# A change to a kernel

A Trainium2 kernel in raw Bass. Each change is traced through the code before it is run; then its result is given, and at the end why.

## The inputs

From the reference program:

~~~python
kernel_name = 'mk_gnn_preln_d4_gnn_r16_37f8c3'
~~~

The reference program's inputs, by name, type and shape:

~~~text
x: float32 [3125, 64]
src: int32 [103125]
dst: int32 [103125]
edge_attr_32: float32 [103125, 32]
edge_attr_64: float32 [103125, 64]
edge_weight: float32 [103125]
edge_weight_n2: float32 [103125]
L0_gnn_W: float32 [64, 64]
L0_gnn_b: float32 [64]
L0_gnn_deg_coeff: float32 [2]
L0_gnn_coeff_param: float32 [3]
L0_gnn_scale_param: float32 [1]
L1_gnn_We: float32 [32, 64]
L1_gnn_be: float32 [64]
L1_gnn_W1: float32 [64, 64]
L1_gnn_b1: float32 [64]
L1_gnn_W2: float32 [64, 64]
L1_gnn_b2: float32 [64]
L1_gnn_eps_gin: float32 []
L1_gnn_gamma: float32 [64]
L1_gnn_beta: float32 [64]
L2_gnn_node_ln_w: float32 [64]
L2_gnn_node_ln_b: float32 [64]
L2_gnn_node_W: float32 [32, 64]
L2_gnn_node_b: float32 [32]
L2_gnn_edge_ln_w: float32 [64]
L2_gnn_edge_ln_b: float32 [64]
L2_gnn_edge_W: float32 [32, 64]
L2_gnn_edge_b: float32 [32]
L2_gnn_red_ln_w: float32 [64]
L2_gnn_red_ln_b: float32 [64]
L2_gnn_red_W: float32 [64, 64]
L2_gnn_red_b: float32 [64]
L3_gnn_W_l: float32 [64, 384]
L3_gnn_W_r: float32 [64, 384]
L3_gnn_att: float32 [6, 64]
L3_gnn_bias: float32 [64]
~~~

## The kernel

This version passes the check below. Parts that the changes do not touch are left out, as marked.

~~~python
import numpy as np
from contextlib import ExitStack, contextmanager
import concourse.bass as bass
from concourse import mybir
F32 = mybir.dt.float32
I32 = mybir.dt.int32
F16 = mybir.dt.float16
BF16 = mybir.dt.bfloat16
ALU = mybir.AluOpType
ACT = mybir.ActivationFunctionType
AX = mybir.AxisListType.X
DVE = mybir.EngineType.DVE
SP = mybir.EngineType.SP
# ... lines 14 to 17 left out
B = 8
# ... lines 19 to 25 left out
TAKEN = GROUP - 1
# ... lines 27 to 30 left out
PB = 2 * B
# ... lines 32 to 47 left out
class Ctx:
# ... lines 49 to 56 left out
    def sem(self, name):
        self.used.append(self.nc.alloc_semaphore(self.phase + name))
        return self.used[-1]
    def sems(self, *names):
        return [self.sem(n) for n in names]
# ... lines 62 to 70 left out
    pass
class Chain:
    def __init__(self, engine, sem):
        self.engine, self.sem, self.count = engine, sem, 0
    def __call__(self, ins):
        self.count += 1
        ins.then_inc(self.sem, 1)
        self.engine.wait_ge(self.sem, self.count)
def pairs(engine, body):
    body(0, False)
    with engine.Fori(1, PAIRS - 1) as t:
        body(t, False)
    body(PAIRS - 1, True)
def by_parity(engine, body):
    for t in (0, 1, 2):
        body(t, t % 2, t // 2)
    with engine.Fori(1, PAIRS // 2 - 1) as u:
        body(2 * u + 1, 1, u)
        body(2 * u + 2, 0, u + 1)
    for t in (PAIRS - 2, PAIRS - 1):
        body(t, t % 2, t // 2)
def by_groups(engine, body):
    body(0)
    with engine.Fori(1, GROUPS // 2 - 1) as u:
        body(u)
    body(GROUPS // 2 - 1)
def live(n):
    return not isinstance(n, int) or n < USED
def batch_starts(nc, k, engine, n):
    return nc.values_load_multi_w_load_instructions(
        k.dst_i[0:1, bass.ds(n * B, B)], [engine], min_val=0, max_val=N,
        skip_runtime_bounds_check_because="dst is a node's number, 0 to N - 1, or N in the padding")[1]
def empty(last, h):
    return last and h >= USED - (BATCHES - 2)
def used_batch(t, h):
    return not empty(not more(t, 1), h)
def behind_one(t, q, m, h):
    return (t, 1, q, m) if h == 0 else (t + 1, 0, 1 - q, m + q)
def live_group(t, m, b):
    return not isinstance(t, int) or GROUP * (m + (b == TAKEN)) + TAKEN < USED
def rounds(b):
    return (USED - b + 3) // 4
def tiles_of(t):
    return min(2 * B, -(-E // P) - t * 2 * B) if isinstance(t, int) else 2 * B
def more(t, ahead):
    return not isinstance(t, int) or t + ahead < PAIRS
def ends_apart(engine, body):
    body(0, True, False)
    with engine.Fori(1, PAIRS - 1) as t:
        body(t, False, False)
    body(PAIRS - 1, False, True)
def wait_past(engine, sem, value):
    if not isinstance(value, int) or value > 0:
        engine.wait_ge(sem, value)
def over(ap, n):
    return ap.unsqueeze(2).to_broadcast([ap.shape[0], ap.shape[1], n])
def rows_over(ap, n):
    return ap.unsqueeze(1).to_broadcast([ap.shape[0], n, ap.shape[1]])
def tiles3(ap, a=B):
    return ap.rearrange("p (a b) -> p a b", a=a)
def setup(nc, k, ins):
    with Ctx(nc, "setup_") as c:
        loaded, chain_s, pool_s, act_s, z_ready, soft_ready, done, x_loaded = c.sems(
            "params_loaded", "dve_step", "pool_step", "act_step",
            "softplus_arg_ready", "softplus_parts_ready", "fold_in_psum", "x_loaded")
        zero_ready, zero_stored, run_ready, run_stored, blocks_ready = c.sems(
            "zeros_ready", "zeros_stored", "src_numbers_ready", "src_numbers_stored", "blocks_cleared")
        hT_ready, hTs_ready, wh_ready, wh_copied, nsq_ready, nrm_ready, table_stored, h_ready, ident_ready, folds_ready, cleared, rows_ready = c.sems(
            "hT_in_psum", "hT_ready", "wh_in_psum", "wh_copied", "norm_square_ready", "norm_ready", "table_stored",
            "h_ready", "ident_ready", "fold_factors_ready", "sums_cleared",
            "node_row_ready")
        nsq = c.sb("nsq", [P, NB])
        hT = c.sb("h_t", [D + 1, NPAD])
        ps = c.ps("node_ps", [P, 7 * 512])
        fold = c.ps("fold_ps", [P, 512])
        chunks = [range(b, min(NB, b + 4)) for b in range(0, NB, 4)]
        banks = [range(b, min(NB, b + 8)) for b in range(0, NB, 8)]
        wh_ps = tiles3(ps[:, 0:NB * D], NB)
        def cols(blocks):
            return slice(blocks[0] * P, (blocks[-1] + 1) * P)
        def rows(blocks):
            return slice(blocks[0], blocks[-1] + 1)
        zeros = c.sb("zeros", [H * B, P])
        w2 = c.sb("deg_v", [P, TILES])
        norm = Norm(c, k)
        run_i = c.sb("src_run_i", [P, TILES], I32)
        run_h = c.sb("src_run_h", [P, TILES], F16)
        half_h = c.sb("src_in_half", [P, TILES], F16)
        side_h = c.sb("src_side", [P, 2, TILES], F16)
        half_ready = c.sem("src_halves_ready")
# ... lines 161 to 167 left out
        loads = [
            (k.vectors[:, :], ins["vectors"].partition_broadcast(P)),
            (k.src_i[:, :], ins["src_t"]), (k.dst_i[:, :], ins["dst_t"]),
# ... lines 171 to 188 left out
        with nc.Block() as block:
# ... lines 190 to 280 left out
            def _(dve):
# ... lines 282 to 292 left out
                dve.sem_inc(ident_ready, 1)
# ... lines 294 to 332 left out
                dve.sem_inc(folds_ready, 1)
# ... lines 334 to 623 left out
def node3(nc, k):
    with Ctx(nc, "node3_") as c:
# ... lines 626 to 630 left out
        with nc.Block() as block:
# ... lines 632 to 643 left out
            def _(dve):
# ... lines 645 to 656 left out
                dve.sem_inc(h_ready, 1)
# ... lines 658 to 733 left out
class Gather:
    def __init__(self, c, k, table, slot, free, buffers=4):
        self.k, self.table, self.slot, self.free, self.buffers = k, table, slot, free, buffers
        self.idx = [c.sb(f"gather_idx{b}", [P, B], I32) for b in range(4)]
        self.gate = c.sem("pool_gate")
        self.idx_loaded = [c.sem(f"idx_loaded{b}") for b in range(4)]
        self.gathered = [c.sem(f"gathered{b}") for b in range(4)]
    def load(self, sp, t, h, q, m):
# ... lines 742 to 744 left out
        wait_past(sp, self.gathered[b], B * 16 * m)
        sp.dma_start(self.idx[b][:, :], self.k.src_t[:, bass.ds(t * 2 * B + h * B, B)]
                     ).then_inc(self.idx_loaded[b], 16)
    def gather(self, nc, pool, t, h, q, m, kept=None):
# ... lines 749 to 751 left out
        pool.wait_ge(self.idx_loaded[b], 16 * (m + 1))
# ... lines 753 to 755 left out
        pool.sem_inc(self.gate, 1)
        for j in range(B):
            nc.gpsimd.indirect_dma_start(
                self.slot(b, j), None, self.table[:, :],
                bass.IndirectOffsetOnAxis(ap=self.idx[b][:, j:j + 1], axis=0)).then_inc(self.gathered[b], 16)
    def first(self, nc, pool, h):
        pool.wait_ge(self.idx_loaded[h], 16)
        for j in range(B):
            nc.gpsimd.indirect_dma_start(
                self.slot(h, j), None, self.table[:, :],
                bass.IndirectOffsetOnAxis(ap=self.idx[h][:, j:j + 1], axis=0)).then_inc(self.gathered[h], 16)
    def loop(self, nc, pool, kept=None, begun=False):
        def body(t, q, m):
            if begun and isinstance(t, int) and t == 0:
                return
            for h in (0, 1):
                if used_batch(t, h):
                    self.gather(nc, pool, t, h, q, m, kept)
        by_parity(pool, body)
def window_starts(nc, k, engine, t, h):
    return nc.values_load_multi_w_load_instructions(
        k.dst_i[0:1, bass.ds(t * 2 * B + h * B, B)], [engine], min_val=0, max_val=N,
        skip_runtime_bounds_check_because="dst is a node's number, 0 to N - 1, or N in the padding")[1]
def onehot(dve, k, out, t, h, row):
    a = row.shape[1]
    own = k.dst_rel[:, bass.ds(t * 2 * B + h * B, B)].unsqueeze(2).unsqueeze(3)
    return dve.tensor_tensor(out.rearrange("p b (a w) -> p b a w", a=a), own.to_broadcast([P, B, a, P // a]),
                             row.unsqueeze(1).to_broadcast([P, B, a, P // a]), ALU.is_equal)
def sums_by_block(k, acc, half):
    at = slice(half * D, (half + 1) * D)
    to = k.sums_t[at, :].rearrange("p (b q) -> p q b", q=P)
    flat = acc[at, :, :].rearrange("p a b -> p (a b)")
    n, end = half * MID, (half + 1) * MID
    while n < end:
        q, b = divmod(n, NB)
        whole = (end - n) // NB if b == 0 else 0
        size = whole * NB if whole else min(NB - b, end - n)
        piece = flat[:, n - half * MID:n - half * MID + size]
        if whole:
            yield to[:, q:q + whole, :], size, piece.rearrange("p (q b) -> p q b", b=NB)
        else:
            yield to[:, q, b:b + size], size, piece
        n += size
def edge0(nc, k):
    BY_ACT = (3, 7, 11, 15)
    BY_DVE = tuple(j for j in range(PB) if j not in BY_ACT)
    NA, NV = len(BY_ACT), len(BY_DVE)
    RING_A, RING_V = 2, 8
    PARTS = ((0, 6), (6, 11), (11, PB))
    CHUNKS = [(o, min(512, MID - o)) for o in range(0, MID, 512)]
    with Ctx(nc, "edge0_") as c:
        idx = [c.sb(f"gather_idx{q}", [P, PB], I32) for q in (0, 1)]
        g = [c.sb(f"src_rows{q}", [P, PB, WH]) for q in (0, 1)]
        win = [c.sb(f"window{q}", [P, PB, WH]) for q in (0, 1)]
        drow = [c.sb(f"dst_row{h}", [P, ROWS], I32) for h in (0, 1)]
        oht = [c.sb(f"onehot_t{h}", [P, ROWS]) for h in (0, 1)]
        wcs = [c.sb(f"dst_rows{q}", [P, PB, WH]) for q in (0, 1)]
        col = [c.sb(f"src_col{q}", [P, PB]) for q in (0, 1)]
        mag = [c.sb(f"magnitude{q}", [P, PB]) for q in (0, 1)]
        neg = [c.sb(f"minus_magnitude{q}", [P, PB]) for q in (0, 1)]
        halves = [c.sb(f"halves{q}", [P, PB, 2, 2, D], F16) for q in (0, 1)]
        v = c.sb("weighted", [P, PB, 2, D])
        ring_v = [c.sb(f"onehot_src{r}", [P, MID], BF16) for r in range(RING_V)]
        ring_a = [c.sb(f"onehot_src_act{r}", [P, MID], BF16) for r in range(RING_A)]
        away = c.sb("distance", [P, MID], F16)
        prod = k.local[:, 0:PB, :]
        s = c.sb("small", [P, 12, PB])
        by_half = c.sb("scale_by_half", [P, PB, 2])
        wc_ps = c.ps("dst_rows_ps", [P, 512])
        acc = c.ps("sums_ps", [P, 4, 512])
        idx_loaded = [c.sem(f"idx_loaded{q}") for q in (0, 1)]
        gathered = [c.sem(f"gathered{q}") for q in (0, 1)]
        rows_loaded = [c.sem(f"rows_loaded{h}") for h in (0, 1)]
        win_loaded = [c.sem(f"window_loaded{q}") for q in (0, 1)]
        (oht_ready, wc_ready, wc_read, hi_ready, lo_ready, hot_v, hot_a, used_v, used_a, away_done,
         all_summed, copied) = c.sems(
            "onehot_t_ready", "dst_rows_in_psum", "dst_rows_read", "hi_ready", "lo_ready",
            "onehot_src_ready", "onehot_src_act_ready", "onehot_src_used", "onehot_src_act_used",
            "distance_done", "all_summed", "sums_copied")
        (prod_done, dot_done, norms_done, col_done, floor_done, recip_done, sim_done, pos_done, neg_done,
         signed_done, size_done, mag_done, minus_done, lift_done, scale_done, part_done, split_done, v_done) = c.sems(
            "prod_done", "dot_done", "norms_done", "col_done", "floor_done", "recip_done", "sim_done",
            "pos_done", "neg_done", "signed_done", "size_done", "mag_done", "minus_magnitude_done",
            "lift_done", "scale_done", "upper_half_done", "scale_split", "v_done")
        gate = c.sem("pool_gate")
        def parts_of(n):
            return wc_ps[:, 0:n * WH].rearrange("p (b d) -> p b d", d=WH)
        def slot_v(q, j):
            return ring_v[(NV * q + BY_DVE.index(j)) % RING_V]
        def slot_a(j):
            return ring_a[BY_ACT.index(j) % RING_A]
# ... lines 847 to 861 stand in the diff
                by_parity(sp, body)
            @block.gpsimd
            def _(pool):
                def body(t, q, m):
                    pool.wait_ge(idx_loaded[q], 16 * (m + 1))
                    wait_past(pool, prod_done, t - 1)
# ... lines 868 to 873 stand in the diff
                by_parity(pool, body)
            @block.tensor
            def _(pe):
                def expand(t, q, m, part):
                    a, b = PARTS[part]
                    pe.wait_ge(win_loaded[q], 16 * PB * (m + 1))
                    pe.wait_ge(oht_ready, 2 * t + 1 + (b > B))
                    wait_past(pe, wc_read, 3 * t + part)
                    out = parts_of(b - a)
                    for j in range(a, b):
                        mm = pe.matmul(out[:, j - a, :], oht[j // B][:, j % B * P:(j % B + 1) * P],
                                       win[q][:, j, :], start=True, stop=True)
                    mm.then_inc(wc_ready, 1)
                def add_up(t, q, j):
                    if j in BY_ACT:
                        a = BY_ACT.index(j)
                        pe.wait_ge(hot_a, NA * t + a + 1)
                        hot, used = slot_a(j), used_a
                    else:
                        pe.wait_ge(hot_v, NV * t + BY_DVE.index(j) + 1)
                        hot, used = slot_v(q, j), used_v
                    first = isinstance(t, int) and t == 0 and j == 0
                    for a in (0, 1):
                        for i, (o, w) in enumerate(CHUNKS):
                            mm = pe.matmul(acc[:, i, 0:w], halves[q][:, j, a, :, :].rearrange("p h d -> p (h d)"),
                                           hot[:, o:o + w], start=first and a == 0, stop=False)
                    mm.then_inc(used, 1)
                for t in (0, 1):
                    for part in range(3):
                        expand(t, t, 0, part)
                def body(t, q, m):
                    pe.wait_ge(lo_ready, t + 1)
                    for j in range(tiles_of(t)):
                        add_up(t, q, j)
                        if j in (1, 5, 9) and more(t, 2):
                            expand(t + 2, q, m + 1, j // 4)
                by_parity(pe, body)
                for i, (o, w) in enumerate(CHUNKS):
                    mm = pe.matmul(acc[:, i, 0:w], k.nothing[:, :], ring_v[0][:, o:o + w],
                                   start=False, stop=True)
                mm.then_inc(all_summed, 1)
            @block.scalar
            def _(act):
                def rows(t, q, part):
                    a, b = PARTS[part]
                    act.wait_ge(wc_ready, 3 * t + part + 1)
                    wait_past(act, v_done, t - 1)
                    act.activation(wcs[q][:, a:b, :], parts_of(b - a), ACT.Copy).then_inc(wc_read, 1)
                def one(t, q, a):
                    j = BY_ACT[a]
                    act.wait_ge(col_done, t + 1)
                    wait_past(act, hot_a, NA * t + a)
                    act.activation(away[:, :], k.node_row[:, :], ACT.Abs, bias=col[q][:, j:j + 1],
                                   scale=-1.0).then_inc(away_done, 1)
                    act.wait_ge(away_done, NA * t + a + 1)
                    act.wait_ge(minus_done, t + 1)
                    wait_past(act, used_a, NA * t + a + 1 - RING_A)
                    act.activation(slot_a(j)[:, :], away[:, :], ACT.Relu, bias=mag[q][:, j:j + 1],
                                   scale=neg[q][:, j:j + 1]).then_inc(hot_a, 1)
                for t in (0, 1):
                    for part in range(3):
                        rows(t, t, part)
                one(0, 0, 0)
                def body(t, q, m):
                    for a in (1, 2, 3):
                        if more(t, 2):
                            rows(t + 2, q, a - 1)
                        if BY_ACT[a] < tiles_of(t):
                            one(t, q, a)
                    if more(t, 1):
                        one(t + 1, 1 - q, 0)
                by_parity(act, body)
                act.wait_ge(all_summed, 1)
                for rows, n, cols in sums_by_block(k, acc, 0):
                    last = act.activation(rows, cols, ACT.Copy)
                last.then_inc(copied, 1)
            @block.vector
            def _(dve):
                def spread(t, h):
                    dve.wait_ge(rows_loaded[h], 16 * (t + 1))
                    wait_past(dve, wc_ready, 3 * t - 1 + h)
                    dve.tensor_tensor(tiles3(oht[h][:, :]), tiles3(drow[h][:, :]),
                                      over(k.win_node[:, bass.ds(t * PB + h * B, B)], P),
                                      ALU.is_equal).then_inc(oht_ready, 1)
                def one(t, q, j):
                    if j >= tiles_of(t):
                        return
                    wait_past(dve, used_v, NV * t + BY_DVE.index(j) + 1 - RING_V)
                    dve.tensor_scalar(slot_v(q, j)[:, :], k.node_row[:, :], col[q][:, j:j + 1],
                                      mag[q][:, j:j + 1], ALU.is_equal, ALU.mult).then_inc(hot_v, 1)
                def products(t, q, m):
                    dve.wait_ge(gathered[q], 16 * (PB * m + tiles_of(t)))
                    dve.wait_ge(wc_read, 3 * t + 3)
                    dve.tensor_tensor(prod, g[q][:, :, 0:D], wcs[q][:, :, 0:D],
                                      ALU.mult).then_inc(prod_done, 1)
                def dots(t, q):
                    dve.wait_ge(prod_done, t + 1)
                    dve.tensor_reduce(s[:, 0, :], prod, AX, ALU.add).then_inc(dot_done, 1)
                def both_norms(t, q):
                    dve.tensor_tensor(s[:, 1, :], g[q][:, :, D], wcs[q][:, :, D], ALU.mult).then_inc(norms_done, 1)
                    wait_past(dve, hot_v, NV * (t - 1))
                    wait_past(dve, hot_a, NA * (t - 1))
                    src = k.src_f[:, bass.ds(t * PB, PB)]
                    dve.tensor_scalar(s[:, 11, :], src, 0.0, float(MID), ALU.is_ge, ALU.mult).then_inc(part_done, 1)
                    dve.wait_ge(part_done, t + 1)
                    dve.scalar_tensor_tensor(col[q][:, :], src, float(QUARTER), s[:, 11, :], ALU.add,
                                             ALU.subtract).then_inc(col_done, 1)
                def floored(t):
                    dve.wait_ge(norms_done, t + 1)
                    dve.tensor_scalar(s[:, 2, :], s[:, 1, :], 1e-8, None, ALU.max).then_inc(floor_done, 1)
                def inverted(t):
                    dve.wait_ge(floor_done, t + 1)
                    dve.reciprocal(s[:, 3, :], s[:, 2, :]).then_inc(recip_done, 1)
                def similarity(t):
                    dve.wait_ge(recip_done, t + 1)
                    dve.wait_ge(dot_done, t + 1)
                    dve.tensor_tensor(s[:, 4, :], s[:, 0, :], s[:, 3, :], ALU.mult).then_inc(sim_done, 1)
                def by_sign(t):
                    cols = bass.ds(t * PB, PB)
                    dve.wait_ge(sim_done, t + 1)
                    dve.scalar_tensor_tensor(s[:, 5, :], s[:, 4, :], 0.0, k.w_pos[:, cols], ALU.max,
                                             ALU.mult).then_inc(pos_done, 1)
                    dve.scalar_tensor_tensor(s[:, 6, :], s[:, 4, :], 0.0, k.w_neg[:, cols], ALU.min,
                                             ALU.mult).then_inc(neg_done, 1)
                def signed(t):
                    dve.wait_ge(pos_done, t + 1)
                    dve.wait_ge(neg_done, t + 1)
                    dve.tensor_tensor(s[:, 7, :], s[:, 5, :], s[:, 6, :], ALU.add).then_inc(signed_done, 1)
                def sized(t, q):
                    dve.wait_ge(signed_done, t + 1)
                    dve.tensor_tensor(s[:, 8, :], s[:, 7, :], wcs[q][:, :, D], ALU.mult).then_inc(size_done, 1)
                def power(t, q):
                    dve.wait_ge(size_done, t + 1)
                    dve.tensor_scalar(mag[q][:, :].bitcast(I32), s[:, 8, :].bitcast(I32), EXPONENT, LEAST,
                                      ALU.bitwise_and, ALU.bitwise_or).then_inc(mag_done, 1)
                def minus(t, q):
# ... lines 1010 to 1018 left out
                def split(t):
                    src = k.src_f[:, bass.ds(t * PB, PB)]
# ... lines 1021 to 1024 left out
                def weighted(t, q):
                    dve.wait_ge(split_done, t + 1)
                    dve.tensor_tensor(v[:, :, :, :], wcs[q][:, :, 0:D].unsqueeze(2).to_broadcast([P, PB, 2, D]),
                                      by_half[:, :, :].unsqueeze(3).to_broadcast([P, PB, 2, D]),
                                      ALU.mult).then_inc(v_done, 1)
                def high(t, q):
                    dve.wait_ge(v_done, t + 1)
                    wait_past(dve, used_v, NV * (t - 1))
# ... lines 1033 to 1059 left out
                def body(t, q, m):
                    n, o = t + 1, 1 - q
                    one(t, q, 0)
                    if more(t, 2):
                        spread(t + 2, 0)
                    one(t, q, 1)
                    if more(t, 1):
                        products(n, o, m + q)
                    one(t, q, 2)
                    if more(t, 1):
                        dots(n, o)
                    one(t, q, 4)
                    if more(t, 1):
                        both_norms(n, o)
                    one(t, q, 5)
                    if more(t, 2):
                        spread(t + 2, 1)
                    if more(t, 1):
                        floored(n)
                    one(t, q, 6)
                    if more(t, 1):
                        inverted(n)
                    one(t, q, 8)
                    if more(t, 1):
                        similarity(n)
                    one(t, q, 9)
                    if more(t, 1):
                        by_sign(n)
                    one(t, q, 10)
                    if more(t, 1):
                        signed(n)
                    one(t, q, 12)
                    if more(t, 1):
# ... lines 1093 to 1095 left out
                    if more(t, 1):
# ... lines 1097 to 1101 left out
                    if more(t, 1):
# ... lines 1103 to 1126 left out
    for i, (before, behind) in enumerate([(k.before, k.behind), (k.kept_before, k.kept_behind)]):
# ... lines 1128 to 1141 left out
def edge1(nc, k):
    RING = 13
    PART = [(NB * p // GROUP, NB * (p + 1) // GROUP) for p in range(GROUP)]
    with Ctx(nc, "edge1_") as c:
        idx = [c.sb(f"gather_idx{p}", [P, B], I32) for p in range(TAKEN)]
# ... lines 1147 to 1154 left out
        high_ready = c.sem("high_halves_ready")
# ... lines 1156 to 1159 left out
        row_ready = c.sem("columns_in_psum")
# ... lines 1161 to 1170 left out
        idx_loaded = [c.sem(f"idx_loaded{p}") for p in range(TAKEN)]
        gathered = [c.sem(f"gathered{p}") for p in range(TAKEN)]
        ea_loaded = [c.sem(f"edge_attr_loaded{p}") for p in range(GROUP)]
        srcb_loaded = [c.sem(f"src_loaded{v}") for v in (0, 1)]
        added = [c.sem(f"added{j}") for j in range(B)]
        (oh_ready, m_ready, msg_ready, sums_ready, hot_ready, hot_used, rowsT_ready, prepared,
         gate) = c.sems(
            "onehot_ready", "msg_in_psum", "msg_ready", "sums_in_psum", "onehot_src_ready",
            "onehot_src_used", "src_rows_t_ready", "buffers_prepared", "pool_gate")
        with nc.Block() as block:
            @block.sync
            def _(sp):
                def numbers(gi, v):
                    wait_past(sp, hot_ready, NB * (gi - 1))
                    sp.dma_start(srcb[v][:, :], k.t_src[bass.ds(GROUP * gi + TAKEN, 1), :].to_broadcast([P, ROWS])
                                 ).then_inc(srcb_loaded[v], 16)
                def body(u):
                    for v in (0, 1):
                        gi = 2 * u + v
                        for p in range(TAKEN):
                            if not live(GROUP * gi + p):
                                continue
                            wait_past(sp, gathered[p], 16 * B * gi)
                            sp.dma_start(idx[p][:, :], k.src_t[:, bass.ds((GROUP * gi + p) * B, B)]
                                         ).then_inc(idx_loaded[p], 16)
                        if live(GROUP * gi + GROUP + TAKEN):
                            numbers(gi + 1, 1 - v)
                        for p in range(GROUP):
                            n = GROUP * gi + p
                            if live(n):
                                wait_past(sp, m_ready, n - TAKEN)
                                sp.dma_start(ea[p][:, :], k.ea32[bass.ds(n, 1)].rearrange("a f e -> (a f) e")
                                             ).then_inc(ea_loaded[p], 16)
                numbers(0, 0)
                by_groups(sp, body)
            @block.gpsimd
            def _(pool):
                def body(u):
                    for v in (0, 1):
                        gi = 2 * u + v
                        for p in range(TAKEN):
                            if not live(GROUP * gi + p):
                                continue
                            pool.wait_ge(idx_loaded[p], 16 * (gi + 1))
                            wait_past(pool, m_ready, GROUP * gi + p - TAKEN)
                            pool.sem_inc(gate, 1)
                            for j in range(B):
                                nc.gpsimd.indirect_dma_start(
                                    g[p][:, j, :], None, k.t_h[:, :],
                                    bass.IndirectOffsetOnAxis(ap=idx[p][:, j:j + 1], axis=0)
                                    ).then_inc(gathered[p], 16)
                by_groups(pool, body)
            @block.tensor
            def _(pe):
# ... lines 1225 to 1233 left out
                def messages(gi, v, p):
# ... lines 1235 to 1237 left out
                    if p < TAKEN:
                        pe.wait_ge(gathered[p], 16 * B * (gi + 1))
# ... lines 1240 to 1270 left out
                def body(u):
                    for v in (0, 1):
                        gi = 2 * u + v
                        for p in range(GROUP):
                            b0, b1 = PART[p]
                            one = (gi, v, p + 1) if p < TAKEN else (gi + 1, 1 - v, 0)
                            two = (gi, v, p + 2) if p + 2 < GROUP else (gi + 1, 1 - v, p + 2 - GROUP)
                            ahead = live(GROUP * gi + GROUP + TAKEN)
                            if ahead and p:
                                select(gi + 1, b0, b0 + 2)
                            if live(GROUP * gi + p + 1):
                                sums(*one)
                            if ahead and p:
                                select(gi + 1, b0 + 2, b0 + 4)
                            if live(GROUP * gi + p + 2):
                                messages(*two)
                            if ahead:
                                select(gi + 1, b0 + 4 if p else b0, b1)
# ... lines 1289 to 1310 left out
                def body(u):
                    for v in (0, 1):
                        gi = 2 * u + v
                        for p in range(GROUP):
                            two = (gi, v, p + 2) if p + 2 < GROUP else (gi + 1, 1 - v, p + 2 - GROUP)
                            if live(GROUP * gi + p + 2):
                                relu(*two)
                        if live(GROUP * gi + GROUP + TAKEN):
                            take(gi + 1)
                by_groups(act, body)
            @block.vector
            def _(dve):
# ... lines 1323 to 1328 left out
                def onehot_of(n, h):
                    dve.tensor_tensor(oh[h][:, :, :], over(k.dst_rel[:, bass.ds(n * B, B)], P),
                                      row[:, :, :].to_broadcast([P, B, P]), ALU.is_equal).then_inc(oh_ready, 1)
                def add(n, h, j, base):
# ... lines 1333 to 1337 left out
                    acc = k.acc_both[half, bass.ds(base, P)]
# ... lines 1339 to 1352 left out
                def body(u):
                    for v in (0, 1):
                        gi = 2 * u + v
                        for p in range(GROUP):
                            n, h = GROUP * gi + p, p % 2
                            b0, b1 = PART[p]
                            ahead = live(GROUP * gi + GROUP + TAKEN)
                            if not live(n):
                                continue
                            dve.wait_ge(sums_ready, n + 1)
                            if live(n + 2):
                                onehot_of(n + 2, h)
                            for j, base in enumerate(batch_starts(nc, k, DVE, n)):
                                add(n, h, j, base)
                                if ahead and b0 + j < b1:
                                    hot(gi + 1, 1 - v, u + v, b0 + j)
                by_groups(dve, body)
def edge2(nc, k, cat, ga, catTp_ready):
    with Ctx(nc, "edge2_") as c:
# ... lines 1372 to 1384 left out
        ea_ready = [c.sem(f"edge_attr_loaded{b}") for b in range(4)]
# ... lines 1386 to 1391 left out
        added = [c.sem(f"added{j}") for j in range(B)]
        row_ready = c.sem("columns_in_psum")
# ... lines 1394 to 1412 left out
        with nc.Block() as block:
            @block.sync
            def _(sp):
                def numbers(sp, m):
                    wait_past(sp, hot_ready, HALVED * m)
                    sp.dma_start(half[:, :], k.t_half[bass.ds(GROUP * m + TAKEN, 1), :].to_broadcast([P, ROWS])
                                 ).then_inc(half_loaded, 16)
                def sides(m):
                    wait_past(sp, taken, 2 * m)
                    for i in (0, 1):
                        sp.dma_start(side[i * D:(i + 1) * D, :],
                                     k.t_side[i][bass.ds(GROUP * m + TAKEN, 1), :].to_broadcast([D, ROWS])
# ... lines 1425 to 1427 left out
                numbers(sp, 0)
                for h in (0, 1):
                    ga.load(sp, 1, h, 1, 0)
                def body(t, q, m):
                    for h in (0, 1):
                        if not used_batch(t, h):
                            continue
                        if used_batch(t, h + 1) and not (isinstance(t, int) and 2 * t + h + 1 < 4):
                            tt, hh, qq, mm = behind_one(t, q, m, h)
                            ga.load(sp, tt, hh, qq, mm)
                        b = 2 * q + h
                        wait_past(sp, hep_ready, 2 * t + h - 3)
                        sp.dma_start(ea[b][:, :, :].rearrange("p i e -> p (i e)"), k.ea64[bass.ds(2 * t + h, 1)].rearrange("a f e -> (a f) e")
                                     ).then_inc(ea_ready[b], 16)
                        if b == 2 and not (isinstance(t, int) and t == 1):
                            numbers(sp, m)
                        if b == TAKEN:
                            sides(m)
# ... lines 1446 to 1450 left out
            def _(pe):
# ... lines 1452 to 1483 left out
                pe.sem_inc(catTp_ready, 2)
# ... lines 1485 to 1490 left out
                def body(t, q, m):
                    first = isinstance(t, int) and t == 0
                    for h in (0, 1):
# ... lines 1494 to 1499 left out
                        else:
                            pe.wait_ge(ga.gathered[b], B * 16 * (m + 1))
# ... lines 1502 to 1552 left out
                def body(t, first, last):
                    for h in (0, 1):
                        if empty(last, h):
                            continue
                        n = 2 * t + h + 1
                        act.wait_ge(catTp_ready, n + 2)
                        act.activation(catT[:, :, :], catTp[:, :, :], ACT.Copy).then_inc(catT_ready, 1)
                        if not empty(last, h + 1):
                            act.wait_ge(hep_ready, n + 1)
                            root(hep[:, :, HALF:HALF + D], 0, n + 1, sq1, std1_ready)
                        act.wait_ge(rp_ready, n)
                        root(rp[:, :, D:2 * D], 1, n, sq2, std2_ready)
                ends_apart(act, body)
            @block.vector
            def _(dve):
                dve.sem_inc(added[B - 2], 1)
                dve.sem_inc(added[B - 1], 2)
# ... lines 1570 to 1639 left out
                def add(n, h, t, m=0, hots=range(0)):
                    dve.wait_ge(sums_ready, n)
                    for j, base in enumerate(window_starts(nc, k, DVE, t, h)):
                        dve.wait_ge(added[j - 2], n if j != 1 else n + 1)
                        acc = k.acc[j % 2][0:D + 1, bass.ds(base, P)]
# ... lines 1645 to 1682 left out
def edge3a(nc, k):
    with Ctx(nc, "edge3a_") as c:
# ... lines 1685 to 1696 left out
        rows_ready = [c.sem(f"rows_loaded{h}") for h in (0, 1)]
        win_ready = [c.sem(f"window_loaded{h}") for h in (0, 1)]
        kept = [c.sem(f"rows_kept{b}") for b in range(4)]
        stored = [c.sem(f"scores_stored{h}") for h in (0, 1)]
# ... lines 1701 to 1703 left out
        nums_ready = c.sem("window_nodes_in_psum")
        fetched = c.sem("early_scores_fetched")
        ga = Gather(c, k, k.t_h3, lambda b, j: g[b][:, j, :], hcTp_ready)
        with nc.Block() as block:
            @block.sync
            def _(sp):
                def load(t, h):
# ... lines 1711 to 1713 left out
                    sp.dma_start(drow[h][:, :], k.dst_row[bass.ds(2 * t + h, 1), :].to_broadcast([P, ROWS])
                                 ).then_inc(rows_ready[h], 16)
                    for j, base in enumerate(window_starts(nc, k, SP, t, h)):
                        sp.dma_start(win[h][:, j, :], k.t_h3[bass.ds(base, P), :]
# ... lines 1718 to 1723 left out
                def body(t, q, m):
                    for h in (0, 1):
                        if not used_batch(t, h):
                            continue
                        b = 2 * q + h
                        sp.wait_ge(ga.gathered[b], B * 16 * (m + 1))
                        if more(t, 2):
                            ga.load(sp, t + 2, h, q, m + 1)
                        sp.dma_start(k.kept[bass.ds(2 * t + h, 1)].rearrange("a p (b d) -> (a p) b d", b=B),
                                     g[b][:, :, :]).then_inc(kept[b], 16)
                        if more(t, 1):
                            load(t + 1, h)
# ... lines 1736 to 1759 left out
                sp.wait_ge(ga.idx_loaded[1], 16 * (rounds(1) + 1))
# ... lines 1761 to 1766 left out
            def _(pe):
                pe.sem_inc(hcTp_ready, 2)
                pe.sem_inc(z_ready, 8)
                pe.sem_inc(scTp_ready, 2)
                def turn(n, h, tt, q, m):
# ... lines 1772 to 1775 left out
                    pe.wait_ge(ga.gathered[b], B * 16 * (m + 1))
# ... lines 1777 to 1794 left out
                def body(t, q, m):
                    first = isinstance(t, int) and t == 0
                    for h in (0, 1):
                        if not used_batch(t, h):
                            continue
                        n = 2 * t + h + 1
                        pe.wait_ge(hcT_ready, n + 1)
                        project(n, h, 0)
                        project(n, h, 1)
                        if used_batch(t, h + 1):
                            tt, hh, qq, mm = behind_one(t, q, m, h)
                            turn(n + 1, hh, tt + 1, qq, mm)
                        if not (first and h == 0):
                            turn_scores(n - 1, 1 - h)
                        project(n, h, 2)
                        project(n, h, 3)
# ... lines 1811 to 1813 left out
            def _(act):
                act.sem_inc(hcT_ready, 1)
                act.sem_inc(scT_ready, 1)
# ... lines 1817 to 1820 left out
                def store(n, h, at, tt):
# ... lines 1822 to 1825 left out
                    act.dma_start(k.scores_d[:, bass.ds(at, 1)].rearrange("h a b e -> h (a b) e"),
                                  scT[h][:, :]).then_inc(stored[h], 16)
                turned(1, 0)
                def body(t, first, last):
                    for h in (0, 1):
                        if empty(last, h):
                            continue
                        n = 2 * t + h + 1
                        if not empty(last, h + 1):
                            turned(n + 1, 1 - h)
                        if not (first and h == 0):
                            store(n - 1, 1 - h, 2 * t + h - 1, t - 1 + h)
# ... lines 1838 to 1846 left out
            def _(dve):
                dve.sem_inc(oht_ready, 2)
                dve.sem_inc(terms_ready, 2)
                dve.sem_inc(summed, 4)
                def nodes(n, h, t):
                    dve.wait_ge(oht_ready, n)
                    dve.tensor_copy(nums[:, h, :], k.win_node[:, bass.ds(t * 2 * B + h * B, B)]
# ... lines 1854 to 1878 left out
                def body(t, last):
                    for h in (0, 1):
                        if empty(last, h):
                            continue
                        n = 2 * t + h + 1
                        weigh(n, 0)
                        if not last:
                            nodes(n + 2, h, t + 1)
                        weigh(n, 1)
                        sum_terms(n, h, 0)
                        if not last:
                            onehot_t(n + 2, h, t + 1)
                        weigh(n, 2)
                        weigh(n, 3)
                        sum_terms(n, h, 1)
# ... lines 1894 to 2045 left out
def edge3b(nc, k):
    POOL_T, ACT_T = range(0, 5), range(5, 8)
    with Ctx(nc, "edge3b_") as c:
# ... lines 2049 to 2056 left out
        row_ready = c.sem("columns_in_psum")
        raw_ready = [c.sem(f"alpha_loaded{h}") for h in (0, 1)]
        st_ready = [c.sem(f"rows_loaded{h}") for h in (0, 1)]
# ... lines 2060 to 2062 left out
        summed = [c.sem(f"sums_in_psum{j}") for j in range(B)]
        added = [c.sem(f"added{j}") for j in range(B)]
# ... lines 2065 to 2070 left out
        with nc.Block() as block:
            @block.sync
            def _(sp):
                def body(t, last):
                    for h in (0, 1):
                        if empty(last, h):
                            continue
                        n = 2 * t + h + 1
                        at = bass.ds(2 * t + h, 1)
                        sp.wait_ge(alp_ready, n)
                        sp.dma_start(raw[h][:, :], k.scores_d[:, at].rearrange("h a b e -> h (a b) e")
                                     ).then_inc(raw_ready[h], 16)
                        for used in (hp_pool, hp_act):
                            sp.wait_ge(used, n)
                        sp.dma_start(st[h][:, :, :], k.kept[at].rearrange("a p (b d) -> (a p) b d", b=B)
                                     ).then_inc(st_ready[h], 16)
                pairs(sp, body)
            @block.gpsimd
            def _(pool):
                pool.sem_inc(hp_pool, 2)
                def body(t, last):
                    for h in (0, 1):
                        if empty(last, h):
                            continue
                        n = 2 * t + h + 1
                        pool.wait_ge(st_ready[h], 16 * (t + 1))
                        pool.wait_ge(summed[B - 1], n)
                        pool.wait_ge(al_ready, n)
                        weigh(nc.gpsimd, h, POOL_T).then_inc(hp_pool, 1)
                pairs(pool, body)
            @block.scalar
            def _(act):
                act.sem_inc(hp_act, 2)
                def body(t, last):
                    for h in (0, 1):
                        if empty(last, h):
                            continue
                        n = 2 * t + h + 1
                        act.wait_ge(st_ready[h], 16 * (t + 1))
                        act.wait_ge(summed[B - 1], n)
                        act.wait_ge(al_ready, n)
                        for j in ACT_T:
                            for a in range(H):
                                w = act.activation(hp[h][:, j, a, :], st[h][:, j, :], ACT.Copy,
                                                   scale=al[h][:, a, j:j + 1])
                        w.then_inc(hp_act, 1)
                pairs(act, body)
            @block.tensor
            def _(pe):
                pe.sem_inc(alp_ready, 2)
                pe.sem_inc(summed[B - 1], 2)
# ... lines 2122 to 2126 left out
                def body(t, last):
                    for h in (0, 1):
                        if empty(last, h):
                            continue
                        n = 2 * t + h + 1
                        if not empty(last, h + 1):
                            alphas(1 - h, t + 1 + h)
                        pe.wait_ge(oh_ready, n)
                        pe.wait_ge(hp_pool, n + 2)
                        for j in range(B):
                            if j == ACT_T[0]:
                                pe.wait_ge(hp_act, n + 2)
                            o = (j + 4) % B
                            pe.wait_ge(added[o], n + starts[o] - (j < 4))
                            for i in range(HP):
                                mm = pe.matmul(sums[j % 4][:, i, :],
                                               hp[h][:, j, 2 * i:2 * i + 2, :].rearrange("p a d -> p (a d)"),
                                               oh[h][:, j, :], start=True, stop=True)
                            mm.then_inc(summed[j], 1)
                pairs(pe, body)
            @block.vector
            def _(dve):
                for j in range(B):
                    if starts[j]:
                        dve.sem_inc(added[j], starts[j])
# ... lines 2152 to 2163 left out
                def body(t, last):
                    for h in (0, 1):
                        if empty(last, h):
                            continue
                        n = 2 * t + h + 1
                        if not empty(last, h + 1):
                            prepare(n + 1, 1 - h, t + h)
                        for j, base in enumerate(window_starts(nc, k, DVE, t, h)):
                            dve.wait_ge(summed[j], n + 2 if j == B - 1 else n)
                            dve.wait_ge(added[j - 2], n + starts[j - 2] - (j < 2))
                            acc = acc3[j % 2][:, :, bass.ds(base, P)]
                            dve.tensor_tensor(acc, acc, sums[j % 4][:, :, :], ALU.add).then_inc(added[j], 1)
                pairs(dve, body)
def build(nc, ins, out):
# ... lines 2178 to 2189 left out
    k.src_t, k.dst_row, k.ea32, k.ea64, k.dst_seq = (
        ins["src_t"], ins["dst_row"], ins["ea32"], ins["ea64"], ins["dst_seq"])
    with Ctx(nc) as c:
# ... lines 2193 to 2216 left out
        (k.deg_coeff, k.coeff, k.scale, k.eps_gin, k.be, k.eb, k.gamma, k.beta, k.rb, k.bias3, k.att_row) = (
            k.vectors[:, sum(widths[:i]):sum(widths[:i + 1])] for i in range(len(widths)))
# ... lines 2219 to 2257 left out
        with Ctx(nc, "layers_") as layers:
# ... lines 2259 to 2269 left out
            with Ctx(nc, "table2_") as shared:
                cat = [shared.sb(f"cat{b}", [P, B // 2, 2, D]) for b in range(4)]
                turned = shared.sem("cat_t_in_psum")
# ... lines 2273 to 2282 left out
def kernel(x, src, dst, edge_attr_32, edge_attr_64, edge_weight, edge_weight_n2, L0_gnn_W, L0_gnn_b,
# ... lines 2284 to 2315 left out
    arrays = {
        "x": padded(x, NPAD),
        "src_t": by_tile(src), "dst_t": by_tile(dst, N),
# ... lines 2319 to 2343 left out
~~~

## The check

Each version is built for the chip and then run in the instruction-level simulator with its race detector on. The run must end, and the outputs must be finite and agree with the reference within bounds. A version can fail by a data race, a semaphore race, a deadlock, NaN or inf, wrong values, a read of memory that it has not written, or a refusal by the build. The simulator fills memory that was never written with NaN and refuses most reads of bytes that still belong to an earlier tile.

## Change 1, to the kernel above

~~~diff
--- before.py
+++ after.py
@@ -847,15 +847,20 @@
         with nc.Block() as block:
             @block.sync
             def _(sp):
-                def body(t, q, m):
+                def numbers(t, q, m):
                     wait_past(sp, gathered[q], 16 * PB * m)
                     sp.dma_start(idx[q][:, :], k.src_t[:, bass.ds(t * PB, PB)]).then_inc(idx_loaded[q], 16)
+                numbers(0, 0, 0)
+                def body(t, q, m):
+                    if more(t, 1):
+                        numbers(t + 1, 1 - q, m + q)
                     for h in (0, 1):
                         wait_past(sp, oht_ready, 2 * t + h - 1)
                         sp.dma_start(drow[h][:, :], k.dst_row[bass.ds(2 * t + h, 1), :].to_broadcast([P, ROWS])
                                      ).then_inc(rows_loaded[h], 16)
                     wait_past(sp, wc_ready, 3 * t - 3)
                     for h in (0, 1):
+                        sp.wait_ge(gathered[q], 16 * (PB * m + min((h + 1) * B, tiles_of(t))))
                         for j, base in enumerate(window_starts(nc, k, SP, t, h)):
                             sp.dma_start(win[q][:, h * B + j, :], k.t_wh[bass.ds(base, P), :]
                                          ).then_inc(win_loaded[q], 16)
@@ -868,6 +873,9 @@
                     wait_past(pool, norms_done, t - 1)
                     pool.sem_inc(gate, 1)
                     for j in range(tiles_of(t)):
+                        if j % B == 0:
+                            wait_past(pool, used_v, NV * (t - 3) + 5 * j // B + 1)
+                            pool.sem_inc(gate, 1)
                         nc.gpsimd.indirect_dma_start(
                             g[q][:, j, :], None, k.t_wh[:, :],
                             bass.IndirectOffsetOnAxis(ap=idx[q][:, j:j + 1], axis=0)).then_inc(gathered[q], 16)
~~~

### Trace

1. The diff, hunk by hunk.
 - SP: the load of `idx[q]` moves into `numbers(t, q, m)`. `numbers(0, 0, 0)` runs first, and body t then issues `numbers(t + 1, 1 - q, m + q)` if `more(t, 1)`. It touches idx, gathered and idx_loaded.
 - SP: before each half's windows there is a new wait on `gathered[q]` for `16 * (PB * m + min((h + 1) * B, tiles_of(t)))`.
 - Pool: before gathers j = 0 and j = 8 there is a wait on `used_v` for `NV * (t - 3) + 5 * j // B + 1`, then `pool.sem_inc(gate, 1)`. No buffer is added.

2. Index arithmetic of `numbers`. Pair 0 loads idx[0] ahead and body 0 (q=0, m=0) calls numbers(1, 1, 0). Body 1 calls numbers(2, 0, 1) and body 2 calls numbers(3, 1, 1). A symbolic odd t = 2u+1 gives (2u+2, 0, u+1), and the even t = 2u+2 gives (2u+3, 1, u+1). Each matches t % 2 and t // 2. Body PAIRS-1 issues none, so each pair is loaded exactly once.

3. Can `numbers(t + 1)` overwrite indices still in use? The set being replaced belongs to pair t-1. `wait_past(sp, gathered[q], 16 * PB * m)`, with the new pair's q and m, demands every gather of that parity so far. For numbers(2) this is gathered[0] >= 256, and pair 0 has exactly 16 gathers. Gathers of pair 2 cannot start before idx_loaded[0] >= 32, so no later increment can help to meet 256. The overwrite is ordered.

4. The idx_loaded counts. Pool waits 16 for pair 0 and 32 for pair 2. The second load needs all gathers of pair 0, which Pool issued after passing 16. No later load can meet an earlier pair's wait.

5. Pool's new wait, by numbers. NV = 12. `5 * j // B` is 0 at j=0 and 5 at j=8, giving 12(t-3)+1 and 12(t-3)+6. Both are non-positive integers for t = 0, 1, 2 (at t=2: -11 and -6) and are skipped. At t=3 they are 1 and 6; at t=10, 85 and 90. PE increments used_v once per Vector tile, in order. The gate has no printed waiter in edge0; its increment only stands between the wait and the gathers.

6. Does making windows follow gathers close a cycle? Windows of pair 0 and 1 need their gathers, which need idx only. PE body t expands pair t+2 after add_up j=1. Those windows need gathers t+2, which need prod_done t+1, norms_done t+1 and used_v 12(t-1)+6. The last belongs to pair t-1, finished on PE. products(t) is in Vector body t-1 and needs wc_read 3t+3, whose expansions PE issued in body t-2. Vector's one(t-1, ...) waits for used_v only eight tiles behind. SP's other waits, oht_ready 2t+h-1 and wc_ready 3t-3, concern earlier pairs. No cycle appears.

7. The last pair. Gathers number tiles_of(t), and SP's h=1 target is `min(16, tiles_of(t))` beyond PB*m. The target is never above what is posted. For h=0 it is min(8, tiles_of(t)). Thus no hang.

8. Which increments can meet the h=0 wait? For pair 0 it is gathered[0] >= 128. Pool runs `for j in range(tiles_of(t))`, each gather with `.then_inc(gathered[q], 16)`. At j=8 Pool's used_v wait is skipped for t<3; later it names an older pair's tiles. Nothing there waits for gathers 0 to 7 to finish. All sixteen may be in flight on one semaphore, with a possible final value of 256 while SP waits at 128. The Trainium skill's DMA page says that two DMAs in flight sharing a semaphore let the later one's early engine completions fill the earlier one's count, and that two DMAs through the same engine are not ordered. So increments of gathers 8 to 15 can meet the wait meant for 0 to 7.

9. Is the wait harmless for the data? The windows write `win[q]`, which the gathers neither read nor write; products waits for the whole pair at 16*(PB*m+tiles). Values would stay right. The fault is therefore in the semaphore itself, not in bytes. At the middle trip t=10, m=5, the target is 16*88=1408 while the gathers run toward 1536: the same pattern.

10. Compare the other DMA counts in edge0. `expand` waits `16 * PB * (m + 1)` on win_loaded even for part 0, which needs six windows, and products waits for the full pair. Rows use a semaphore per h. The h=0 wait is the printed one aimed inside a group of unordered increments. The h=1 wait covers the full pair, and pair t+2 cannot yet be gathered, since its idx load comes later on SP.

11. Weighing. Index rotation, liveness and data ordering all close. The outstanding fault is the half-pair wait on gathered[q], which different gathers' increments can meet from the first pair on. Whether the detector treats gathers from one Pool queue as ordered is the remaining doubt. The forecast is a semaphore race at SP's h=0 wait.

Verdict before the run: it fails with a semaphore race (chance of passing: 30 in 100).

### Result

The version failed with a semaphore race.

~~~text
SemaphoreRace: SP (I-427) waits for semaphore $102 edge0_gathered0 >= 128, which can be met by Pool (I-1383) (incremented it to 16), Pool (I-1386) (incremented it to 32), Pool (I-1389) (incremented it to 48), Pool (I-1392) (incremented it to 64), Pool (I-1395) (incremented it to 80), Pool (I-1398) (incremented it to 96), Pool (I-1401) (incremented it to 112), Pool (I-1404) (incremented it to 128) and also by Pool (I-1408) (incremented it to 144), Pool (I-1411) (incremented it to 160), Pool (I-1414) (incremented it to 176), Pool (I-1417) (incremented it to 192), Pool (I-1420) (incremented it to 208), Pool (I-1423) (incremented it to 224), Pool (I-1426) (incremented it to 240), Pool (I-1429) (incremented it to 256): on hardware the wait may pass after either.
~~~

## Trying a fix

Step 8 names the fault: SP (I-427) wants edge0_gathered0 >= 128, and gathers 8 to 15 (I-1408 to I-1429) can supply it. They must come after gathers 0 to 7 land; a Pool wait before j = B orders both halves, leaving every count unchanged.

~~~diff
--- before.py
+++ after.py
@@ -876,4 +876,6 @@
                         if j % B == 0:
                             wait_past(pool, used_v, NV * (t - 3) + 5 * j // B + 1)
+                            if j:
+                                pool.wait_ge(gathered[q], 16 * (PB * m + B))
                             pool.sem_inc(gate, 1)
                         nc.gpsimd.indirect_dma_start(
~~~

Gathers 8 to 15 are issued only after `gathered[q]` holds the first eight, so their increments follow those that SP's half wait counts. Pool's wait needs only gathers already issued, so it closes no cycle; a last pair of at most eight tiles never reaches it. No semaphore or buffer is added. The remaining risk is a fault elsewhere that this early message hid. Chance of passing: 88 in 100.

The patched version passed the check.

The run confirms that holding gathers 8 to 15 behind Pool's wait removes the race and creates no deadlock in the simulator; the patched version was not run on a chip. The patch orders more than needed and gives up the overlap of a pair's two halves. "They must come after gathers 0 to 7 land" is too strong: a semaphore for each half would also separate the counts. No other printed place needs the same mend.

## Why change 1 failed

The rule is a settled point of how waits are checked: an increment that a wait for at least a count did not count is safe when ordered after the wait, or after the increments that the wait counted. Before the change, each wait on `gathered[q]` took whole pairs, and that parity's next gathers needed a later idx load.

On a chip the wait could pass early, but it guards no bytes. Gathers write `g`, windows write `win`. Reuse of `win` is held by `wc_ready`, and `products` and `numbers` wait for full counts. Only window timing would shift (not run), so only the checker objects.

The trace in hindsight. The forecast was right, and step 8 decided it. Step 9 rightly separates the race from the data, and its 1408 and 1536 recount correctly, as do step 5's 1 and 6, 85 and 90. The result settles step 11's open doubt: the checker does not treat indirect gathers issued from one Pool queue as completing in order. Step 6's absence of a cycle agrees with the patched version, which keeps those waits and adds one on gathers that Pool has already issued. The passing run showed no second fault.

To carry over. When a change adds a wait for part of a batch of DMAs that share one semaphore, check whether any increment of the batch's later DMAs is ordered neither after that wait nor after the increments that it counts. If so, the partial count identifies no particular transfers: give each part its own semaphore, or make the issuer wait, before it issues the later part, for the earlier part or for a signal given after the partial wait, at the price of their overlap.
